# A change to a kernel

A Trainium2 kernel in raw Bass. Each change is traced through the code before it is run; then its result is given, and at the end why.

## The inputs

From the reference program:

~~~python
kernel_name = 'mk_conv_seq_d1_conv_nchw256_86b073'
~~~

The reference program's inputs, by name, type and shape:

~~~text
x: float32 [32, 256, 56, 56]
L0_conv_w1: float32 [128, 128, 3, 3]
L0_conv_w2: float32 [128, 128, 3, 3]
L0_conv_bn1_gamma: float32 [128]
L0_conv_bn1_beta: float32 [128]
L0_conv_bn1_mean: float32 [128]
L0_conv_bn1_var: float32 [128]
L0_conv_bn2_gamma: float32 [128]
L0_conv_bn2_beta: float32 [128]
L0_conv_bn2_mean: float32 [128]
L0_conv_bn2_var: float32 [128]
L0_conv_move0_bias: float32 [128]
L0_conv_move1_bias: float32 [128]
~~~

## The kernel

This version passes the check below.

~~~python
import concourse.bass as bass
from concourse import mybir
from contextlib import ExitStack
IMAGES = 32
P = 128
HALF = P // 2
SIDE = 56
PIX = SIDE * SIDE
TAPS = 9
EPS = 1e-5
RADIX = 2047.0
ROUNDER = 1.5 * 2.0 ** 23
HROWS = SIDE // 2
VROWS = HROWS + 2
PITCH = SIDE + 2
CHUNK_ROWS = 7
CHUNKS = HROWS // CHUNK_ROWS
CHUNK = CHUNK_ROWS * SIDE
BANK = 512
HPIX = HROWS * SIDE
SLOTS = 4
GAMMA, BETA, MEAN, VAR, MOVE0, MOVE1 = 0, 2, 4, 6, 8, 9
def steps(fori, head=2, turns=IMAGES // SLOTS - 1):
    for c in range(head):
        yield 0, c
    with fori(0, turns) as it:
        for c in range(head, head + SLOTS):
            yield it, c
    for c in range(head, IMAGES + 2 - SLOTS * turns):
        yield turns, c
def image(it, c):
    if isinstance(it, int) and not 0 <= SLOTS * it + c < IMAGES:
        return None
    return it * SLOTS + c, c % SLOTS, it + c // SLOTS
def binary_block(nc, x, w1, w2, params, out):
    fp32, fp16 = mybir.dt.float32, mybir.dt.float16
    ALU, ACT = mybir.AluOpType, mybir.ActivationFunctionType
    ctx = ExitStack()
    with ctx:
        def sb(name, shape, dt):
            return ctx.enter_context(nc.sbuf_tensor(name, shape, dt))
        def sem(name):
            return ctx.enter_context(nc.semaphore(name))
        act = [sb(f"act{s}", [P, PIX], fp32) for s in range(SLOTS)]
        mix = [sb(f"mix{s}", [P, PIX], fp32) for s in range(SLOTS)]
        idle = [sb(f"idle{s}", [P, PIX], fp32) for s in range(SLOTS)]
        upper = [sb(f"upper{k}", [P, VROWS * SIDE], fp16) for k in (1, 2)]
        lower = [sb(f"lower{k}", [P, VROWS * SIDE], fp16) for k in (1, 2)]
        packed = [sb(f"packed{k}", [P, 2 + VROWS * PITCH + 2], fp16) for k in (1, 2)]
        rounded = [sb(f"rounded{k}", [P, HPIX], fp32) for k in (1, 2)]
        low_conv = [sb(f"low_conv{k}", [P, HPIX], fp16) for k in (1, 2)]
        signs = [sb(f"signs{k}", [P, TAPS * P], fp16) for k in (1, 2)]
        unpack = sb("unpack", [P, P], fp16)
        par = sb("par", [P, 10], fp32)
        t = sb("t", [P, 32], fp32)
        conv = [ctx.enter_context(nc.psum_tensor(f"conv{k}", [P, CHUNKS * BANK], fp32)) for k in (1, 2)]
        raw_w = [act[SLOTS - 1][:, k * TAPS * P:(k + 1) * TAPS * P] for k in (0, 1)]
        sv, ss, sr, sq, inv = (t[:, 2 * k:2 * k + 2] for k in range(5))
        bias, gain, low, high = (t[:, 2 * k:2 * k + 2] for k in range(5, 9))
        shift = t[:, 18:19]
        thresh = t[:, 19:20]
        idle_add = t[:, 20:21]
        mean_inv = t[:, 22:24]
        clip_bias = t[:, 24:26]
        s_par = sem("s_par")
        s_w = sem("s_w")
        s_var = sem("s_var")
        s_sqrt = sem("s_sqrt")
        s_chain = sem("s_chain")
        s_params = sem("s_params")
        s_unpack0 = sem("s_unpack0")
        s_unpack = sem("s_unpack")
        s_signs = sem("s_signs")
        act_in = [sem(f"act_in{s}") for s in range(SLOTS)]
        mix_in = [sem(f"mix_in{s}") for s in range(SLOTS)]
        idle_in = [sem(f"idle_in{s}") for s in range(SLOTS)]
        mix_out = [sem(f"mix_out{s}") for s in range(SLOTS)]
        idle_out = [sem(f"idle_out{s}") for s in range(SLOTS)]
        halves_ready = [sem(f"halves_ready{k}") for k in (1, 2)]
        packed_ready = [sem(f"packed_ready{k}") for k in (1, 2)]
        conv_ready = [sem(f"conv_ready{k}") for k in (1, 2)]
        rounded_ready = [sem(f"rounded_ready{k}") for k in (1, 2)]
        low_ready = [sem(f"low_ready{k}") for k in (1, 2)]
        up_ready = [sem(f"up_ready{k}") for k in (1, 2)]
        low_summed = [sem(f"low_summed{k}") for k in (1, 2)]
        up_summed = [sem(f"up_summed{k}") for k in (1, 2)]
        mix_clipped = sem("mix_clipped")
        idle_clipped = sem("idle_clipped")
        out_clipped = sem("out_clipped")
        idle_final = sem("idle_final")
        out_final = sem("out_final")
        def rows(tile, first, count, pitch=SIDE):
            return tile[:, first * pitch:(first + count) * pitch]
        def bank_view(k):
            return conv[k][:, :].rearrange("p (c n) -> p c n", n=BANK)[:, :, 0:CHUNK]
        def chunk_view(ap):
            return ap.rearrange("p (c n) -> p c n", n=CHUNK)
        block = ctx.enter_context(nc.Block())
        @block.sync
        def _(sp):
            sp.dma_start(par[:, :], params).then_inc(s_par, 16)
            def channels(n, first, count):
                return x[bass.ds(n, 1), first:first + count, :].rearrange("a p n -> (a p) n")
            def load_act(n, slot, turn, reused=True):
                if reused:
                    sp.wait_ge(mix_clipped, n - (SLOTS - 1))
                    sp.wait_ge(idle_clipped, n - (SLOTS - 1))
                sp.dma_start(act[slot][:, :], channels(n, 0, P)).then_inc(act_in[slot], 16)
            def load_idle(n, slot, turn, reused=True):
                if reused:
                    sp.wait_ge(idle_out[slot], turn * 32)
                sp.dma_start(idle[slot][0:HALF, :], channels(n, P + HALF, HALF)).then_inc(idle_in[slot], 16)
            def load_mix(n, slot, turn, reused=True):
                if reused:
                    sp.wait_ge(mix_out[slot], turn * 32)
                sp.dma_start(mix[slot][HALF:P, :], channels(n, P, HALF)).then_inc(mix_in[slot], 16)
            def store(tile, ready, done, n, slot, turn, lanes):
                sp.wait_ge(ready, n + 1)
                for first, channel in lanes:
                    dst = out[bass.ds(n, 1), :, channel, :].rearrange("a j n -> (a j) n")
                    sp.dma_start(dst, tile[slot][first:first + HALF, :]).then_inc(done[slot], 16)
            load_act(*image(0, 0), reused=False)
            for k, w in enumerate((w1, w2)):
                sp.dma_start(raw_w[k], w).then_inc(s_w, 16)
            load_act(*image(0, 1), reused=False)
            load_mix(*image(0, 0), reused=False)
            load_idle(*image(0, 0), reused=False)
            load_idle(*image(0, 1), reused=False)
            for it, c in steps(sp.Fori, head=SLOTS - 1, turns=IMAGES // SLOTS - 2):
                act_next, mix_next, idle_now, mix_now = (image(it, c + d) for d in (2, 1, -1, -2))
                peeled = isinstance(it, int) and it == 0
                if act_next:
                    if peeled and c == 1:
                        sp.wait_ge(s_signs, 1)
                    load_act(*act_next, reused=not peeled or c + 2 >= SLOTS)
                if idle_now:
                    store(idle, idle_final, idle_out, *idle_now, ((0, 3), (HALF, 1)))
                if act_next:
                    load_idle(*act_next, reused=not peeled or c + 2 >= SLOTS)
                if mix_now:
                    store(mix, out_final, mix_out, *mix_now, ((HALF, 2), (0, 0)))
                if mix_next:
                    load_mix(*mix_next, reused=not peeled or c + 1 >= SLOTS)
            for s in range(SLOTS):
                sp.wait_ge(idle_out[s], 32 * (IMAGES // SLOTS))
                sp.wait_ge(mix_out[s], 32 * (IMAGES // SLOTS))
        @block.vector
        def _(dve):
            links = [0]
            def link(ins):
                links[0] += 1
                ins.then_inc(s_chain, 1)
                dve.wait_ge(s_chain, links[0])
            def pack(k, src, thr, n, reused=True):
                if reused:
                    dve.wait_ge(packed_ready[k], n)
                nc.vector.tensor_scalar(rows(upper[k], 1, HROWS + 1), rows(src, 0, HROWS + 1), thr, (RADIX + 1) / 2,
                                        ALU.is_ge, ALU.subtract)
                nc.vector.tensor_scalar(rows(lower[k], 0, HROWS + 1), rows(src, HROWS - 1, HROWS + 1), thr, RADIX,
                                        ALU.is_ge, ALU.mult).then_inc(halves_ready[k], 1)
                dve.wait_ge(halves_ready[k], n + 1)
                if reused:
                    dve.wait_ge(conv_ready[k], n)
                inner = packed[k][:, 2:2 + VROWS * PITCH].rearrange("p (r c) -> p r c", c=PITCH)[:, :, 0:SIDE]
                nc.vector.tensor_tensor(inner, upper[k][:, :].rearrange("p (r c) -> p r c", c=SIDE),
                                        lower[k][:, :].rearrange("p (r c) -> p r c", c=SIDE),
                                        ALU.add).then_inc(packed_ready[k], 1)
            def sum_low(k, tile, n):
                dve.wait_ge(low_ready[k], n + 1)
                nc.vector.scalar_tensor_tensor(out=rows(tile, HROWS, HROWS), in0=low_conv[k][:, :],
                                               scalar=gain[:, k:k + 1], in1=rows(tile, HROWS, HROWS),
                                               op0=ALU.mult, op1=ALU.add).then_inc(low_summed[k], 1)
            def sum_up(k, tile, n):
                dve.wait_ge(up_ready[k], n + 1)
                x_up = chunk_view(rows(tile, 0, HROWS))
                nc.vector.scalar_tensor_tensor(out=x_up, in0=bank_view(k), scalar=gain[:, k:k + 1], in1=x_up,
                                               op0=ALU.mult, op1=ALU.add).then_inc(up_summed[k], 1)
            def clip(k, lanes, dst, src, n, done):
                dve.wait_ge(low_summed[k], n + 1)
                dve.wait_ge(up_summed[k], n + 1)
                nc.vector.tensor_scalar(dst[lanes, :], src[lanes, :], high[lanes, k:k + 1], low[lanes, k:k + 1],
                                        ALU.min, ALU.max).then_inc(done, 1)
            for k in (0, 1):
                nc.vector.memset(rows(upper[k], 0, 1), -RADIX / 2)
                nc.vector.memset(rows(lower[k], VROWS - 1, 1), RADIX / 2)
                ins = nc.vector.memset(packed[k][:, :], 0.0)
            link(ins)
            dve.wait_ge(s_par, 16)
            nc.vector.tensor_scalar(sv, par[:, VAR:VAR + 2], EPS, None, ALU.add).then_inc(s_var, 1)
            dve.wait_ge(act_in[0], 16)
            pack(0, act[0], 0.0, 0, reused=False)
            dve.wait_ge(s_w, 32)
            for k in (0, 1):
                link(nc.vector.tensor_scalar(signs[k][:, :], raw_w[k], 0.0, 2.0, ALU.is_ge, ALU.mult))
                ins = nc.vector.tensor_scalar(signs[k][:, :], signs[k][:, :], 1.0, None, ALU.subtract)
            ins.then_inc(s_signs, 1)
            dve.wait_ge(s_sqrt, 1)
            link(nc.vector.reciprocal(sr, ss))
            link(nc.vector.tensor_tensor(sq, sv, sr, ALU.mult))
            link(nc.vector.tensor_tensor(sr, ss, sq, ALU.add))
            link(nc.vector.tensor_scalar(sq, sr, 0.5, None, ALU.mult))
            link(nc.vector.reciprocal(sr, sq))
            link(nc.vector.tensor_tensor(inv, par[:, GAMMA:GAMMA + 2], sr, ALU.mult))
            link(nc.vector.tensor_tensor(mean_inv, par[:, MEAN:MEAN + 2], inv, ALU.mult))
            link(nc.vector.tensor_tensor(bias, par[:, BETA:BETA + 2], mean_inv, ALU.subtract))
            link(nc.vector.tensor_scalar(gain, inv, 2.0, None, ALU.mult))
            link(nc.vector.tensor_copy(shift[0:HALF, :], bias[0:HALF, 0:1]))
            link(nc.vector.tensor_copy(shift[HALF:P, :], par[HALF:P, MOVE0:MOVE0 + 1]))
            link(nc.vector.tensor_scalar(thresh, shift, -1.0, None, ALU.mult))
            link(nc.vector.tensor_copy(clip_bias[:, 0:1], bias[:, 0:1]))
            link(nc.vector.tensor_tensor(clip_bias[:, 1:2], bias[:, 1:2], shift, ALU.add))
            link(nc.vector.tensor_scalar(low, clip_bias, -1.0, -1.0, ALU.mult, ALU.add))
            link(nc.vector.tensor_scalar(high, clip_bias, -1.0, 1.0, ALU.mult, ALU.add))
            link(nc.vector.tensor_tensor(idle_add[0:HALF, :], par[0:HALF, MOVE0:MOVE0 + 1],
                                         par[0:HALF, MOVE1:MOVE1 + 1], ALU.add))
            nc.vector.tensor_tensor(idle_add[HALF:P, :], bias[HALF:P, 0:1], par[HALF:P, MOVE1:MOVE1 + 1],
                                    ALU.add).then_inc(s_params, 1)
            dve.wait_ge(s_params, 1)
            for it, c in steps(dve.Fori):
                now, before, last, ahead = (image(it, c + d) for d in (0, -1, -2, 1))
                if last:
                    n, slot, turn = last
                    sum_low(1, mix[slot], n)
                    sum_up(1, mix[slot], n)
                if before:
                    n, slot, turn = before
                    dve.wait_ge(mix_in[slot], turn * 16 + 16)
                    dve.wait_ge(mix_clipped, n + 1)
                    pack(1, mix[slot], thresh, n, reused=last is not None)
                if last:
                    n, slot, turn = last
                    clip(1, slice(0, P), mix[slot], mix[slot], n, out_clipped)
                if ahead:
                    n, slot, turn = ahead
                    dve.wait_ge(act_in[slot], turn * 16 + 16)
                    pack(0, act[slot], 0.0, n)
                if now:
                    n, slot, turn = now
                    sum_low(0, act[slot], n)
                    sum_up(0, act[slot], n)
                    dve.wait_ge(mix_in[slot], turn * 16 + 16)
                    clip(0, slice(0, HALF), mix[slot], act[slot], n, mix_clipped)
                    dve.wait_ge(idle_in[slot], turn * 16 + 16)
                    clip(0, slice(HALF, P), idle[slot], act[slot], n, idle_clipped)
        @block.tensor
        def _(pe):
            def taps(k, first, count):
                for tap in range(first, first + count):
                    kh, kw = divmod(tap, 3)
                    for chunk in range(CHUNKS):
                        at = 2 + (chunk * CHUNK_ROWS + kh) * PITCH + kw - 1
                        window = packed[k][:, at:at + CHUNK_ROWS * PITCH].rearrange("p (r c) -> p r c", c=PITCH)
                        ins = nc.tensor.matmul(conv[k][:, chunk * BANK:chunk * BANK + CHUNK],
                                               signs[k][:, tap * P:(tap + 1) * P], window[:, :, 0:SIDE],
                                               start=(tap == 0), stop=(tap == TAPS - 1))
                return ins
            def take_off(k, n):
                pe.wait_ge(low_ready[k], n + 1)
                for chunk in range(CHUNKS):
                    ins = nc.tensor.matmul(conv[k][:, chunk * BANK:chunk * BANK + CHUNK], unpack[:, :],
                                           low_conv[k][:, chunk * CHUNK:(chunk + 1) * CHUNK],
                                           start=False, stop=True, skip_group_check=True)
                ins.then_inc(up_ready[k], 1)
            pe.wait_ge(s_signs, 1)
            pe.wait_ge(s_unpack, 1)
            for it, c in steps(pe.Fori):
                now, before, last = (image(it, c - d) for d in range(3))
                if now:
                    n = now[0]
                    pe.wait_ge(packed_ready[0], n + 1)
                    if before:
                        pe.wait_ge(up_summed[0], n)
                    taps(0, 0, 5)
                if last:
                    take_off(1, last[0])
                if now:
                    taps(0, 5, TAPS - 5).then_inc(conv_ready[0], 1)
                if before:
                    n = before[0]
                    pe.wait_ge(packed_ready[1], n + 1)
                    if last:
                        pe.wait_ge(up_summed[1], n)
                    taps(1, 0, 6)
                if now:
                    take_off(0, now[0])
                if before:
                    taps(1, 6, TAPS - 6).then_inc(conv_ready[1], 1)
        @block.scalar
        def _(act_engine):
            act_engine.wait_ge(s_var, 1)
            nc.scalar.activation(ss, sv, ACT.Sqrt).then_inc(s_sqrt, 1)
            act_engine.wait_ge(s_params, 1)
            def round_low(k, n):
                act_engine.wait_ge(conv_ready[k], n + 1)
                nc.scalar.activation(chunk_view(rounded[k][:, :]), bank_view(k), ACT.Copy, bias=ROUNDER,
                                     scale=1.0 / RADIX).then_inc(rounded_ready[k], 1)
            def narrow_low(k, n, reused):
                act_engine.wait_ge(rounded_ready[k], n + 1)
                if reused:
                    act_engine.wait_ge(low_summed[k], n)
                    act_engine.wait_ge(up_ready[k], n)
                nc.scalar.activation(low_conv[k][:, :], rounded[k][:, :], ACT.Copy, bias=-ROUNDER,
                                     scale=1.0).then_inc(low_ready[k], 1)
            for it, c in steps(act_engine.Fori):
                now, before, last = (image(it, c - d) for d in range(3))
                if now:
                    round_low(0, now[0])
                    narrow_low(0, now[0], before)
                if before:
                    n, slot, turn = before
                    act_engine.wait_ge(idle_in[slot], turn * 16 + 16)
                    act_engine.wait_ge(idle_clipped, n + 1)
                    nc.scalar.activation(idle[slot][:, :], idle[slot][:, :], ACT.Identity,
                                         bias=idle_add).then_inc(idle_final, 1)
                if last:
                    n, slot, turn = last
                    act_engine.wait_ge(out_clipped, n + 1)
                    nc.scalar.activation(mix[slot][:, :], mix[slot][:, :], ACT.Identity,
                                         bias=clip_bias[:, 1:2]).then_inc(out_final, 1)
                if before:
                    round_low(1, before[0])
                    narrow_low(1, before[0], last)
        @block.gpsimd
        def _(pool):
            nc.gpsimd.memset(unpack[:, :], 0.0).then_inc(s_unpack0, 1)
            pool.wait_ge(s_unpack0, 1)
            nc.gpsimd.affine_select(out=unpack[:, :], in_=unpack[:, :], compare_op=ALU.not_equal, fill=-RADIX,
                                    base=0, pattern=[[-1, P]], channel_multiplier=1).then_inc(s_unpack, 1)
def kernel(x, L0_conv_w1, L0_conv_w2, L0_conv_bn1_gamma, L0_conv_bn1_beta, L0_conv_bn1_mean, L0_conv_bn1_var,
           L0_conv_bn2_gamma, L0_conv_bn2_beta, L0_conv_bn2_mean, L0_conv_bn2_var, L0_conv_move0_bias,
           L0_conv_move1_bias):
    import numpy as np
    import concourse.bacc as bacc
    from concourse.bass_utils import run_bass_kernel_spmd
    even, odd = np.arange(0, P, 2), np.arange(1, P, 2)
    order = np.concatenate([even, odd])
    a = [np.asarray(v) for v in (L0_conv_bn1_gamma, L0_conv_bn2_gamma, L0_conv_bn1_beta, L0_conv_bn2_beta,
                                 L0_conv_bn1_mean, L0_conv_bn2_mean, L0_conv_bn1_var, L0_conv_bn2_var)]
    for k in (1, 3, 5, 7):
        a[k] = a[k][order]
    move0, move1 = np.asarray(L0_conv_move0_bias), np.asarray(L0_conv_move1_bias)
    a += [np.concatenate([move0[HALF:], move0[:HALF]]), move1[np.concatenate([odd, even])]]
    arrays = {
        "x": np.ascontiguousarray(np.asarray(x)).reshape(IMAGES, 2 * P, PIX),
        "w1": np.ascontiguousarray(np.asarray(L0_conv_w1).transpose(1, 2, 3, 0)).reshape(P, TAPS * P),
        "w2": np.ascontiguousarray(np.asarray(L0_conv_w2)[order][:, order].transpose(1, 2, 3, 0)).reshape(P, TAPS * P),
        "params": np.ascontiguousarray(np.stack(a, axis=1)),
    }
    nc = bacc.Bacc("TRN2", target_bir_lowering=False, num_devices=1)
    aps = {n: nc.dram_tensor(n, v.shape, mybir.dt.float32, kind="ExternalInput").ap() for n, v in arrays.items()}
    out = nc.dram_tensor("out", (IMAGES, HALF, 4, PIX), mybir.dt.float32, kind="ExternalOutput").ap()
    binary_block(nc, aps["x"], aps["w1"], aps["w2"], aps["params"], out)
    r = run_bass_kernel_spmd(nc, [arrays], core_ids=[0])
    return r.results[0]["out"].reshape(IMAGES, 2 * P, SIDE, SIDE)
~~~

## The check

Each version is built for the chip and then run in the instruction-level simulator with its race detector on. The run must end, and the outputs must be finite and agree with the reference within bounds. A version can fail by a data race, a semaphore race, a deadlock, NaN or inf, wrong values, a read of memory that it has not written, or a refusal by the build. The simulator fills memory that was never written with NaN and refuses most reads of bytes that still belong to an earlier tile.

## Change 1, to the kernel above

~~~diff
--- before.py
+++ after.py
@@ -18,20 +18,27 @@
 CHUNK = CHUNK_ROWS * SIDE
 BANK = 512
 HPIX = HROWS * SIDE
-SLOTS = 4
+MAIN_SLOTS = 8
+SIDE_SLOTS = 4
+STEPS = IMAGES + 3
+AHEAD = 4
 GAMMA, BETA, MEAN, VAR, MOVE0, MOVE1 = 0, 2, 4, 6, 8, 9
-def steps(fori, head=2, turns=IMAGES // SLOTS - 1):
+def steps(fori, unroll, head, turns):
     for c in range(head):
         yield 0, c
     with fori(0, turns) as it:
-        for c in range(head, head + SLOTS):
+        for c in range(head, head + unroll):
             yield it, c
-    for c in range(head, IMAGES + 2 - SLOTS * turns):
+    for c in range(head, STEPS - unroll * turns):
         yield turns, c
-def image(it, c):
-    if isinstance(it, int) and not 0 <= SLOTS * it + c < IMAGES:
+def image(it, c, unroll=MAIN_SLOTS):
+    if isinstance(it, int) and not 0 <= unroll * it + c < IMAGES:
         return None
-    return it * SLOTS + c, c % SLOTS, it + c // SLOTS
+    return it * unroll + c
+def main_slot(it, c):
+    return c % MAIN_SLOTS, it + c // MAIN_SLOTS
+def side_slot(it, c):
+    return c % SIDE_SLOTS, it * (MAIN_SLOTS // SIDE_SLOTS) + c // SIDE_SLOTS
 def binary_block(nc, x, w1, w2, params, out):
     fp32, fp16 = mybir.dt.float32, mybir.dt.float16
     ALU, ACT = mybir.AluOpType, mybir.ActivationFunctionType
@@ -41,9 +48,8 @@
             return ctx.enter_context(nc.sbuf_tensor(name, shape, dt))
         def sem(name):
             return ctx.enter_context(nc.semaphore(name))
-        act = [sb(f"act{s}", [P, PIX], fp32) for s in range(SLOTS)]
-        mix = [sb(f"mix{s}", [P, PIX], fp32) for s in range(SLOTS)]
-        idle = [sb(f"idle{s}", [P, PIX], fp32) for s in range(SLOTS)]
+        main = [sb(f"main{s}", [P, PIX], fp32) for s in range(MAIN_SLOTS)]
+        side = [sb(f"side{s}", [P, PIX], fp32) for s in range(SIDE_SLOTS)]
         upper = [sb(f"upper{k}", [P, VROWS * SIDE], fp16) for k in (1, 2)]
         lower = [sb(f"lower{k}", [P, VROWS * SIDE], fp16) for k in (1, 2)]
         packed = [sb(f"packed{k}", [P, 2 + VROWS * PITCH + 2], fp16) for k in (1, 2)]
@@ -54,12 +60,12 @@
         par = sb("par", [P, 10], fp32)
         t = sb("t", [P, 32], fp32)
         conv = [ctx.enter_context(nc.psum_tensor(f"conv{k}", [P, CHUNKS * BANK], fp32)) for k in (1, 2)]
-        raw_w = [act[SLOTS - 1][:, k * TAPS * P:(k + 1) * TAPS * P] for k in (0, 1)]
+        raw_w = [main[MAIN_SLOTS - 1][:, k * TAPS * P:(k + 1) * TAPS * P] for k in (0, 1)]
         sv, ss, sr, sq, inv = (t[:, 2 * k:2 * k + 2] for k in range(5))
         bias, gain, low, high = (t[:, 2 * k:2 * k + 2] for k in range(5, 9))
         shift = t[:, 18:19]
         thresh = t[:, 19:20]
-        idle_add = t[:, 20:21]
+        side_add = t[:, 20:21]
         mean_inv = t[:, 22:24]
         clip_bias = t[:, 24:26]
         s_par = sem("s_par")
@@ -71,11 +77,11 @@
         s_unpack0 = sem("s_unpack0")
         s_unpack = sem("s_unpack")
         s_signs = sem("s_signs")
-        act_in = [sem(f"act_in{s}") for s in range(SLOTS)]
-        mix_in = [sem(f"mix_in{s}") for s in range(SLOTS)]
-        idle_in = [sem(f"idle_in{s}") for s in range(SLOTS)]
-        mix_out = [sem(f"mix_out{s}") for s in range(SLOTS)]
-        idle_out = [sem(f"idle_out{s}") for s in range(SLOTS)]
+        act_in = [sem(f"act_in{s}") for s in range(MAIN_SLOTS)]
+        mix_in = [sem(f"mix_in{s}") for s in range(MAIN_SLOTS)]
+        main_out = [sem(f"main_out{s}") for s in range(MAIN_SLOTS)]
+        side_in = [sem(f"side_in{s}") for s in range(SIDE_SLOTS)]
+        side_out = [sem(f"side_out{s}") for s in range(SIDE_SLOTS)]
         halves_ready = [sem(f"halves_ready{k}") for k in (1, 2)]
         packed_ready = [sem(f"packed_ready{k}") for k in (1, 2)]
         conv_ready = [sem(f"conv_ready{k}") for k in (1, 2)]
@@ -84,10 +90,9 @@
         up_ready = [sem(f"up_ready{k}") for k in (1, 2)]
         low_summed = [sem(f"low_summed{k}") for k in (1, 2)]
         up_summed = [sem(f"up_summed{k}") for k in (1, 2)]
-        mix_clipped = sem("mix_clipped")
-        idle_clipped = sem("idle_clipped")
-        out_clipped = sem("out_clipped")
-        idle_final = sem("idle_final")
+        clipped = [sem(f"clipped{k}") for k in (1, 2)]
+        moved = sem("moved")
+        side_added = sem("side_added")
         out_final = sem("out_final")
         def rows(tile, first, count, pitch=SIDE):
             return tile[:, first * pitch:(first + count) * pitch]
@@ -101,49 +106,55 @@
             sp.dma_start(par[:, :], params).then_inc(s_par, 16)
             def channels(n, first, count):
                 return x[bass.ds(n, 1), first:first + count, :].rearrange("a p n -> (a p) n")
-            def load_act(n, slot, turn, reused=True):
-                if reused:
-                    sp.wait_ge(mix_clipped, n - (SLOTS - 1))
-                    sp.wait_ge(idle_clipped, n - (SLOTS - 1))
-                sp.dma_start(act[slot][:, :], channels(n, 0, P)).then_inc(act_in[slot], 16)
-            def load_idle(n, slot, turn, reused=True):
-                if reused:
-                    sp.wait_ge(idle_out[slot], turn * 32)
-                sp.dma_start(idle[slot][0:HALF, :], channels(n, P + HALF, HALF)).then_inc(idle_in[slot], 16)
-            def load_mix(n, slot, turn, reused=True):
-                if reused:
-                    sp.wait_ge(mix_out[slot], turn * 32)
-                sp.dma_start(mix[slot][HALF:P, :], channels(n, P, HALF)).then_inc(mix_in[slot], 16)
-            def store(tile, ready, done, n, slot, turn, lanes):
-                sp.wait_ge(ready, n + 1)
-                for first, channel in lanes:
-                    dst = out[bass.ds(n, 1), :, channel, :].rearrange("a j n -> (a j) n")
-                    sp.dma_start(dst, tile[slot][first:first + HALF, :]).then_inc(done[slot], 16)
-            load_act(*image(0, 0), reused=False)
+            def load_act(it, c, reused=True):
+                slot, turn = main_slot(it, c)
+                if reused:
+                    sp.wait_ge(main_out[slot], turn * 32)
+                sp.dma_start(main[slot][:, :], channels(image(it, c), 0, P)).then_inc(act_in[slot], 16)
+            def load_side(it, c, reused=True):
+                slot, turn = side_slot(it, c)
+                if reused:
+                    sp.wait_ge(side_out[slot], turn * 32)
+                sp.dma_start(side[slot][0:HALF, :], channels(image(it, c), P + HALF, HALF)).then_inc(side_in[slot], 16)
+            def load_mix(it, c):
+                slot, turn = main_slot(it, c)
+                sp.wait_ge(moved, image(it, c) + 1)
+                sp.dma_start(main[slot][HALF:P, :], channels(image(it, c), P, HALF)).then_inc(mix_in[slot], 16)
+            def store(n, tile, first, channel, done):
+                dst = out[bass.ds(n, 1), :, channel, :].rearrange("a j n -> (a j) n")
+                sp.dma_start(dst, tile[first:first + HALF, :]).then_inc(done, 16)
+            load_act(0, 0, reused=False)
             for k, w in enumerate((w1, w2)):
                 sp.dma_start(raw_w[k], w).then_inc(s_w, 16)
-            load_act(*image(0, 1), reused=False)
-            load_mix(*image(0, 0), reused=False)
-            load_idle(*image(0, 0), reused=False)
-            load_idle(*image(0, 1), reused=False)
-            for it, c in steps(sp.Fori, head=SLOTS - 1, turns=IMAGES // SLOTS - 2):
-                act_next, mix_next, idle_now, mix_now = (image(it, c + d) for d in (2, 1, -1, -2))
+            load_act(0, 1, reused=False)
+            load_side(0, 0, reused=False)
+            for c in range(2, AHEAD):
+                load_act(0, c, reused=False)
+            for it, c in steps(sp.Fori, MAIN_SLOTS, head=4, turns=3):
                 peeled = isinstance(it, int) and it == 0
-                if act_next:
-                    if peeled and c == 1:
+                if image(it, c + AHEAD) is not None:
+                    if peeled and c + AHEAD == MAIN_SLOTS - 1:
                         sp.wait_ge(s_signs, 1)
-                    load_act(*act_next, reused=not peeled or c + 2 >= SLOTS)
-                if idle_now:
-                    store(idle, idle_final, idle_out, *idle_now, ((0, 3), (HALF, 1)))
-                if act_next:
-                    load_idle(*act_next, reused=not peeled or c + 2 >= SLOTS)
-                if mix_now:
-                    store(mix, out_final, mix_out, *mix_now, ((HALF, 2), (0, 0)))
-                if mix_next:
-                    load_mix(*mix_next, reused=not peeled or c + 1 >= SLOTS)
-            for s in range(SLOTS):
-                sp.wait_ge(idle_out[s], 32 * (IMAGES // SLOTS))
-                sp.wait_ge(mix_out[s], 32 * (IMAGES // SLOTS))
+                    load_act(it, c + AHEAD, reused=not peeled or c + AHEAD >= MAIN_SLOTS)
+                if image(it, c + 1) is not None:
+                    load_side(it, c + 1, reused=not peeled or c + 1 >= SIDE_SLOTS)
+                n = image(it, c - 1)
+                if n is not None:
+                    load_mix(it, c - 1)
+                    slot = side_slot(it, c - 1)[0]
+                    store(n, side[slot], HALF, 1, side_out[slot])
+                    sp.wait_ge(side_added, n + 1)
+                    store(n, side[slot], 0, 3, side_out[slot])
+                n = image(it, c - 3)
+                if n is not None:
+                    slot = main_slot(it, c - 3)[0]
+                    sp.wait_ge(out_final, n + 1)
+                    store(n, main[slot], HALF, 2, main_out[slot])
+                    store(n, main[slot], 0, 0, main_out[slot])
+            for s in range(SIDE_SLOTS):
+                sp.wait_ge(side_out[s], 32 * (IMAGES // SIDE_SLOTS))
+            for s in range(MAIN_SLOTS):
+                sp.wait_ge(main_out[s], 32 * (IMAGES // MAIN_SLOTS))
         @block.vector
         def _(dve):
             links = [0]
@@ -175,11 +186,11 @@
                 x_up = chunk_view(rows(tile, 0, HROWS))
                 nc.vector.scalar_tensor_tensor(out=x_up, in0=bank_view(k), scalar=gain[:, k:k + 1], in1=x_up,
                                                op0=ALU.mult, op1=ALU.add).then_inc(up_summed[k], 1)
-            def clip(k, lanes, dst, src, n, done):
+            def clip(k, tile, n):
                 dve.wait_ge(low_summed[k], n + 1)
                 dve.wait_ge(up_summed[k], n + 1)
-                nc.vector.tensor_scalar(dst[lanes, :], src[lanes, :], high[lanes, k:k + 1], low[lanes, k:k + 1],
-                                        ALU.min, ALU.max).then_inc(done, 1)
+                nc.vector.tensor_scalar(tile[:, :], tile[:, :], high[:, k:k + 1], low[:, k:k + 1],
+                                        ALU.min, ALU.max).then_inc(clipped[k], 1)
             for k in (0, 1):
                 nc.vector.memset(rows(upper[k], 0, 1), -RADIX / 2)
                 nc.vector.memset(rows(lower[k], VROWS - 1, 1), RADIX / 2)
@@ -188,7 +199,7 @@
             dve.wait_ge(s_par, 16)
             nc.vector.tensor_scalar(sv, par[:, VAR:VAR + 2], EPS, None, ALU.add).then_inc(s_var, 1)
             dve.wait_ge(act_in[0], 16)
-            pack(0, act[0], 0.0, 0, reused=False)
+            pack(0, main[0], 0.0, 0, reused=False)
             dve.wait_ge(s_w, 32)
             for k in (0, 1):
                 link(nc.vector.tensor_scalar(signs[k][:, :], raw_w[k], 0.0, 2.0, ALU.is_ge, ALU.mult))
@@ -211,37 +222,33 @@
             link(nc.vector.tensor_tensor(clip_bias[:, 1:2], bias[:, 1:2], shift, ALU.add))
             link(nc.vector.tensor_scalar(low, clip_bias, -1.0, -1.0, ALU.mult, ALU.add))
             link(nc.vector.tensor_scalar(high, clip_bias, -1.0, 1.0, ALU.mult, ALU.add))
-            link(nc.vector.tensor_tensor(idle_add[0:HALF, :], par[0:HALF, MOVE0:MOVE0 + 1],
+            link(nc.vector.tensor_tensor(side_add[0:HALF, :], par[0:HALF, MOVE0:MOVE0 + 1],
                                          par[0:HALF, MOVE1:MOVE1 + 1], ALU.add))
-            nc.vector.tensor_tensor(idle_add[HALF:P, :], bias[HALF:P, 0:1], par[HALF:P, MOVE1:MOVE1 + 1],
+            nc.vector.tensor_tensor(side_add[HALF:P, :], bias[HALF:P, 0:1], par[HALF:P, MOVE1:MOVE1 + 1],
                                     ALU.add).then_inc(s_params, 1)
             dve.wait_ge(s_params, 1)
-            for it, c in steps(dve.Fori):
-                now, before, last, ahead = (image(it, c + d) for d in (0, -1, -2, 1))
-                if last:
-                    n, slot, turn = last
-                    sum_low(1, mix[slot], n)
-                    sum_up(1, mix[slot], n)
-                if before:
-                    n, slot, turn = before
+            for it, c in steps(dve.Fori, MAIN_SLOTS, head=4, turns=3):
+                now, before, last, ahead = (image(it, c + d) for d in (0, -2, -3, 1))
+                if last is not None:
+                    tile = main[main_slot(it, c - 3)[0]]
+                    sum_low(1, tile, last)
+                    sum_up(1, tile, last)
+                if before is not None:
+                    slot, turn = main_slot(it, c - 2)
                     dve.wait_ge(mix_in[slot], turn * 16 + 16)
-                    dve.wait_ge(mix_clipped, n + 1)
-                    pack(1, mix[slot], thresh, n, reused=last is not None)
-                if last:
-                    n, slot, turn = last
-                    clip(1, slice(0, P), mix[slot], mix[slot], n, out_clipped)
-                if ahead:
-                    n, slot, turn = ahead
+                    dve.wait_ge(clipped[0], before + 1)
+                    pack(1, main[slot], thresh, before, reused=last is not None)
+                if last is not None:
+                    clip(1, tile, last)
+                if ahead is not None:
+                    slot, turn = main_slot(it, c + 1)
                     dve.wait_ge(act_in[slot], turn * 16 + 16)
-                    pack(0, act[slot], 0.0, n)
-                if now:
-                    n, slot, turn = now
-                    sum_low(0, act[slot], n)
-                    sum_up(0, act[slot], n)
-                    dve.wait_ge(mix_in[slot], turn * 16 + 16)
-                    clip(0, slice(0, HALF), mix[slot], act[slot], n, mix_clipped)
-                    dve.wait_ge(idle_in[slot], turn * 16 + 16)
-                    clip(0, slice(HALF, P), idle[slot], act[slot], n, idle_clipped)
+                    pack(0, main[slot], 0.0, ahead)
+                if now is not None:
+                    tile = main[main_slot(it, c)[0]]
+                    sum_low(0, tile, now)
+                    sum_up(0, tile, now)
+                    clip(0, tile, now)
         @block.tensor
         def _(pe):
             def taps(k, first, count):
@@ -263,28 +270,26 @@
                 ins.then_inc(up_ready[k], 1)
             pe.wait_ge(s_signs, 1)
             pe.wait_ge(s_unpack, 1)
-            for it, c in steps(pe.Fori):
-                now, before, last = (image(it, c - d) for d in range(3))
-                if now:
-                    n = now[0]
-                    pe.wait_ge(packed_ready[0], n + 1)
-                    if before:
-                        pe.wait_ge(up_summed[0], n)
+            for it, c in steps(pe.Fori, 1, head=3, turns=IMAGES - 3):
+                now, before, last = (image(it, c - d, 1) for d in (0, 2, 3))
+                if now is not None:
+                    pe.wait_ge(packed_ready[0], now + 1)
+                    if not isinstance(now, int) or now > 0:
+                        pe.wait_ge(up_summed[0], now)
                     taps(0, 0, 5)
-                if last:
-                    take_off(1, last[0])
-                if now:
+                if last is not None:
+                    take_off(1, last)
+                if now is not None:
                     taps(0, 5, TAPS - 5).then_inc(conv_ready[0], 1)
-                if before:
-                    n = before[0]
-                    pe.wait_ge(packed_ready[1], n + 1)
-                    if last:
-                        pe.wait_ge(up_summed[1], n)
-                    taps(1, 0, 6)
-                if now:
-                    take_off(0, now[0])
-                if before:
-                    taps(1, 6, TAPS - 6).then_inc(conv_ready[1], 1)
+                if before is not None:
+                    pe.wait_ge(packed_ready[1], before + 1)
+                    if last is not None:
+                        pe.wait_ge(up_summed[1], before)
+                    taps(1, 0, 4)
+                if now is not None:
+                    take_off(0, now)
+                if before is not None:
+                    taps(1, 4, TAPS - 4).then_inc(conv_ready[1], 1)
         @block.scalar
         def _(act_engine):
             act_engine.wait_ge(s_var, 1)
@@ -301,31 +306,29 @@
                     act_engine.wait_ge(up_ready[k], n)
                 nc.scalar.activation(low_conv[k][:, :], rounded[k][:, :], ACT.Copy, bias=-ROUNDER,
                                      scale=1.0).then_inc(low_ready[k], 1)
-            for it, c in steps(act_engine.Fori):
-                now, before, last = (image(it, c - d) for d in range(3))
-                if now:
-                    round_low(0, now[0])
-                    narrow_low(0, now[0], before)
-                if before:
-                    n, slot, turn = before
-                    act_engine.wait_ge(idle_in[slot], turn * 16 + 16)
-                    act_engine.wait_ge(idle_clipped, n + 1)
-                    nc.scalar.activation(idle[slot][:, :], idle[slot][:, :], ACT.Identity,
-                                         bias=idle_add).then_inc(idle_final, 1)
-                if last:
-                    n, slot, turn = last
-                    act_engine.wait_ge(out_clipped, n + 1)
-                    nc.scalar.activation(mix[slot][:, :], mix[slot][:, :], ACT.Identity,
+            for it, c in steps(act_engine.Fori, MAIN_SLOTS, head=4, turns=3):
+                now, leaving, before, last = (image(it, c - d) for d in (0, 1, 2, 3))
+                if leaving is not None:
+                    slot, turn = side_slot(it, c - 1)
+                    tile = main[main_slot(it, c - 1)[0]]
+                    act_engine.wait_ge(side_in[slot], turn * 16 + 16)
+                    act_engine.wait_ge(clipped[0], leaving + 1)
+                    nc.scalar.activation(side[slot][HALF:P, :], tile[HALF:P, :], ACT.Identity,
+                                         bias=side_add[HALF:P, :]).then_inc(moved, 1)
+                if now is not None:
+                    round_low(0, now)
+                    narrow_low(0, now, reused=not isinstance(now, int) or now > 0)
+                if leaving is not None:
+                    nc.scalar.activation(side[slot][0:HALF, :], side[slot][0:HALF, :], ACT.Identity,
+                                         bias=side_add[0:HALF, :]).then_inc(side_added, 1)
+                if last is not None:
+                    tile = main[main_slot(it, c - 3)[0]]
+                    act_engine.wait_ge(clipped[1], last + 1)
+                    nc.scalar.activation(tile[:, :], tile[:, :], ACT.Identity,
                                          bias=clip_bias[:, 1:2]).then_inc(out_final, 1)
-                if before:
-                    round_low(1, before[0])
-                    narrow_low(1, before[0], last)
-        @block.gpsimd
-        def _(pool):
-            nc.gpsimd.memset(unpack[:, :], 0.0).then_inc(s_unpack0, 1)
-            pool.wait_ge(s_unpack0, 1)
-            nc.gpsimd.affine_select(out=unpack[:, :], in_=unpack[:, :], compare_op=ALU.not_equal, fill=-RADIX,
-                                    base=0, pattern=[[-1, P]], channel_multiplier=1).then_inc(s_unpack, 1)
+                if before is not None:
+                    round_low(1, before)
+                    narrow_low(1, before, reused=last is not None)
 def kernel(x, L0_conv_w1, L0_conv_w2, L0_conv_bn1_gamma, L0_conv_bn1_beta, L0_conv_bn1_mean, L0_conv_bn1_var,
            L0_conv_bn2_gamma, L0_conv_bn2_beta, L0_conv_bn2_mean, L0_conv_bn2_var, L0_conv_move0_bias,
            L0_conv_move1_bias):
~~~

### Trace

1. The diff, hunk by hunk.
   - Constants: `SLOTS` becomes `MAIN_SLOTS = 8`, `SIDE_SLOTS = 4`, `STEPS = 35`, `AHEAD = 4`. `steps` and `image` take an unroll, and `main_slot` and `side_slot` are new.
   - SBUF: `act`, `mix` and `idle` (four each) become `main` (eight) and `side` (four). `raw_w` moves to `main[7]`, and `idle_add` is renamed `side_add`.
   - Semaphores: `main_out`, `side_in`, `side_out`, `clipped[2]`, `moved` and `side_added` replace the mix/idle ones other than `mix_in`, and `out_clipped`.
   - Sync: loads and stores are rewritten, and `load_mix` waits on `moved`.
   - Vector: `clip` works in place on all 128 partitions, and conv 2 trails by 2 and 3 steps.
   - Tensor: unroll is 1, with tap splits of 5/4 and 4/5.
   - Scalar: a new move of `main[HALF:P]` into `side[HALF:P]`, then the additions.
   - GpSimd: the whole `@block.gpsimd` body is deleted.

2. Space. Before, there were 4 + 4 + 4 = 12 tiles of `[P, PIX]` fp32; now 8 + 4 = 12. The total is unchanged. `raw_w` needs 2 * 1152 = 2304 elements of 3136, so it fits in `main[7]`.

3. Do the step counts cover all images? Main loops: head 0..3, then `it` 0..2 with `c` 4..11, giving steps 4..27, then `it = 3` with `c` 4..10, giving steps 28..34. That is 35 steps, and step 34 handles image 31 as `last`. In the last loop trip `c + AHEAD` = 15 with `it = 2` gives image 31, in range. At `it = 0, c = 4`, `c - 3` gives image 1, in range. On the tensor engine with unroll 1: head 0..2, 29 turns at `c = 3` give steps 3..31, and the tail `it = 29`, `c` 3..5 gives 32..34. The counts agree.

4. Slot and turn numbers. `it = 1, c = 4` is image 12: `main_slot` gives slot 4, turn 1, and 12 = 8 + 4. `side_slot` gives slot 0, turn 2 + 1 = 3, and 12 = 3 * 4. Both are right.

5. Can the load into `main[7]` overwrite the raw weights? At peeled `c = 3`, `c + AHEAD == 7`, so `sp.wait_ge(s_signs, 1)` comes first. The increment on `s_signs` is on the last `signs` instruction. The read of `raw_w[1]` belongs to the `link`ed instruction before it. This closes.

6. Reuse of the main tile halves. `load_mix` overwrites `main[HALF:P]` after `sp.wait_ge(moved, image(it, c) + 1)`. The scalar move that increments `moved` reads those partitions after `clipped[0]`. The vector engine waits for `mix_in` before `pack(1, ...)`. The chain is ordered.

7. Reuse of side tiles. The move writes `side[HALF:P]` after `side_in[slot]` reaches `turn * 16 + 16`. The load behind it waited `side_out[slot]` at `turn * 32`, which covers both stores of the previous holder. The last addition writes `side[0:HALF]`, and the store from partition 0 waits on `side_added`. Closed.

8. Now the removed block. It held four facts: the memset of `unpack`, the increment of `s_unpack0`, the wait on it, and the `affine_select` that fills the diagonal with `-RADIX` and ends with `.then_inc(s_unpack, 1)`. Does any of these appear elsewhere in the new version? No hunk adds a write of `unpack` or an increment of `s_unpack`. The unchanged vector prologue has memsets of `upper`, `lower` and `packed` only. The host arrays are still `x`, `w1`, `w2`, `params`, so no DMA brings the matrix in either.

9. Who still needs them? The tensor block keeps, as context lines of the diff, `pe.wait_ge(s_signs, 1)` and `pe.wait_ge(s_unpack, 1)`, ahead of its loop. `take_off` also keeps `unpack[:, :]` as its stationary operand. `s_signs` reaches 1 from the vector engine. `s_unpack` stays at 0, since its only increment was in the deleted block. The tensor queue therefore stops before its first matmul on every schedule.

10. How far do the others get?
    - Vector: packs image 0 (`packed_ready[0]` = 1), makes the signs, computes the parameters with the scalar engine's `Sqrt`, and enters step 0 with `ahead = 1`. `pack(0, main[1], 0.0, 1)` passes `packed_ready[0] >= 1`, writes `upper` and `lower`, passes `halves_ready[0] >= 2`, and then waits at `conv_ready[0] >= 1`. Only the tensor engine increments that.
    - Scalar: passes `s_params`, then `round_low(0, 0)` waits for `conv_ready[0] >= 1`.
    - Sync: step 0 loads image 4 and side 1; step 1 loads image 5 and side 2, then `load_mix(0, 0)` waits for `moved >= 1`. The scalar engine would raise `moved` only after `clipped[0] >= 1`, which lies behind the vector stop.

    All four queues are stopped.

11. Could another fault come earlier than this stop? The accesses made before it are loads into `main[0..5]`, `side[0..2]`, `raw_w` and `par`, all to distinct bytes; the memsets of `upper`, `lower` and `packed`; the packs behind `act_in[0]` and `act_in[1]`; the `signs` instructions behind `s_w`; the linked parameter chain; and one `Sqrt` behind `s_var`. Overwriting `upper[0]` for image 1 waits for the add that read it through `packed_ready[0]`. None of these conflicts. The unwritten `unpack` would be a fault as a matmul operand, but `take_off(0, 0)` sits behind the same wait and is never issued.

12. Weighing. The certain fault is the wait on `s_unpack` with no increment left, met on every schedule before any matmul. The read of an unwritten `unpack` is second and masked by the first. Operand legality raises nothing: the new scalar move starts input and output at partition 64 in SBUF, with a `[64, 1]` bias from the same partitions. The forecast is a run that never ends.

Verdict before the run: it deadlocks (chance of passing: 2 in 100).

### Result

The version deadlocked.

~~~text
DeadlockException: Deadlock detected!
simulate(): machine quiescent with 10 timeline(s) still parked — deadlock:
  The program has branches, so an instruction said to be still to come may never run.
  Core 0: PE is stuck at I-1087 (EventSemaphore, just before kernel.py:260): s_unpack (Sem107) is 0 and must be >= 1. Nothing found on this core adds to it.
  Core 0: PL is stuck at I-1795 (EventSemaphore): barrier_Pool_Activation_PE_DVE_SP_gather (Sem96) is 0 and must be >= 4. SP I-1792 (Drain) would add 1, but comes 175 instructions after I-65, where SP is stuck; 3 more instructions would add to it.
  Core 0: DVE is stuck at I-591 (TensorTensor, kernel.py:176): conv_ready1 (Sem145) is 0 and must be >= 1. PE I-1123 (Matmult, kernel.py:260) would add 1, but comes 36 instructions after I-1087, where PE is stuck; 3 more instructions would add to it.
  Core 0: ACT is stuck at I-1450 (Activation, kernel.py:300): conv_ready1 (Sem145) is 0 and must be >= 1. PE I-1123 (Matmult, kernel.py:260) would add 1, but comes 36 instructions after I-1087, where PE is stuck; 3 more instructions would add to it.
  Core 0: SP is stuck at I-65 (DMACopy, kernel.py:122): moved (Sem1
~~~

## Trying a fix

Steps 8 to 10 found this fault. PE's line shows s_unpack (Sem107) at 0 against 1 at I-1087; the DVE and ACT lines show conv_ready1 at 0 behind it. SP's cut line names moved. The change must regain the deleted producer of unpack and its increments.

~~~diff
--- before.py
+++ after.py
@@ -330,4 +330,10 @@
                     round_low(1, before)
                     narrow_low(1, before, reused=last is not None)
+        @block.gpsimd
+        def _(pool):
+            nc.gpsimd.memset(unpack[:, :], 0.0).then_inc(s_unpack0, 1)
+            pool.wait_ge(s_unpack0, 1)
+            nc.gpsimd.affine_select(out=unpack[:, :], in_=unpack[:, :], compare_op=ALU.not_equal, fill=-RADIX,
+                                    base=0, pattern=[[-1, P]], channel_multiplier=1).then_inc(s_unpack, 1)
 def kernel(x, L0_conv_w1, L0_conv_w2, L0_conv_bn1_gamma, L0_conv_bn1_beta, L0_conv_bn1_mean, L0_conv_bn1_var,
            L0_conv_bn2_gamma, L0_conv_bn2_beta, L0_conv_bn2_mean, L0_conv_bn2_var, L0_conv_move0_bias,
~~~

The memset, wait and affine_select fill unpack before s_unpack reaches 1, so PE passes its wait and take_off reads written values. No tile is added. The risk is a fault in the new pipeline that the stop hid: slot reuse through main_out and side_out, the half handed over through moved, or the peeled steps. Recounting those waits shows producers in earlier or already reachable positions, which weighs strongly towards a pass. Chance of passing: 92 in 100.

The patched version passed the check.

The run confirms the cause and, in the simulator only since the patched version was not run on a chip, the new pipeline that the stop had hidden. The patch cures the fault: `unpack` is written before `s_unpack` rises. It gives up only the deletion of the GpSimd body and adds no order between the other queues beyond the wait they already had. A matrix built on the host and loaded by DMA would be another place to mend; no run tested it.

## Why change 1 failed

The deciding rule comes from the code and the message: a wait needs an increment that some queue issues. Before the change, the GpSimd body protected both the wait and the operand, since its `affine_select` wrote the matrix and raised the semaphore on completion. Deleting the wait alone would leave `unpack` unwritten (not run). A chip would hang too; the Trainium skill's page on debugging hangs names an unsatisfiable semaphore wait as a cause.

The trace in hindsight. The verdict before the run was right. Steps 8 and 9 decided it and hold, and step 10 placed the stops of the vector, scalar and sync queues where the message shows them.

The result settles that the stop comes first. The second fault named, the unwritten `unpack`, stayed masked behind the same wait; the patched version lacks it, since its GpSimd block writes the matrix before `s_unpack` rises. The full counts of step 3 and the buffer reuse of steps 6 and 7 lay beyond the stop in the deadlocked run; the patched version, with the same lines, ran through them in the simulator.

To carry over. When a rewrite deletes an engine's whole block, list each buffer it wrote and each semaphore it raised, then search the remaining engines for reads and waits on them, unchanged lines such as `pe.wait_ge(s_unpack, 1)` included.
